# A change to a kernel

A Trainium2 kernel in raw Bass. Each change is traced through the code before it is run; then its result is given, and at the end why.

## The inputs

The reference program's inputs, by name, type and shape:

~~~text
x: float32 [6250, 256]
src: int32 [100000]
dst: int32 [100000]
edge_weight: float32 [100000]
L0_gnn_W_src: float32 [256, 256]
L0_gnn_gamma: float32 [256]
L0_gnn_beta: float32 [256]
L0_ffn_W1: float32 [256, 1024]
L0_ffn_b1: float32 [1024]
L0_ffn_Wg: float32 [1024, 8]
L0_ffn_bg: float32 [8]
L0_ffn_Wd: float32 [8, 1024, 256]
L0_ffn_bd: float32 [8, 256]
L1_gnn_W: float32 [256, 256]
L1_gnn_b: float32 [256]
L1_gnn_W1: float32 [256, 256]
L1_gnn_b1: float32 [256]
L1_gnn_W2: float32 [256, 256]
L1_gnn_b2: float32 [256]
L1_ffn_Wg: float32 [256, 8]
L1_ffn_bg: float32 [8]
L1_ffn_bias: float32 [8]
L1_ffn_W1: float32 [8, 256, 512]
L1_ffn_b1: float32 [8, 512]
L1_ffn_W2: float32 [8, 512, 256]
L1_ffn_b2: float32 [8, 256]
~~~

## The kernel

This version passes the check below. Parts that the changes do not touch are left out, as marked.

~~~python
import numpy as np
import concourse.bass as bass
from concourse import mybir
from concourse.bass import IndirectOffsetOnAxis, ds
F32 = mybir.dt.float32
I32 = mybir.dt.int32
U16 = mybir.dt.uint16
U32 = mybir.dt.uint32
BF16 = mybir.dt.bfloat16
ALU = mybir.AluOpType
ACT = mybir.ActivationFunctionType
AX = mybir.AxisListType
ENG = mybir.EngineType
P = 128
N = 6250
D = 256
T = -(-N // P)
LAST = N - (T - 1) * P
KD = D // P
NE = 100000
CH = -(-NE // P)
EC = CH
EL = NE - (P - 1) * EC
ITEMS = CH + T - 1
IJ = -(-ITEMS // P)
AW = D + 1
# ... lines 27 to 35 left out
GC = 5
# ... lines 37 to 43 left out
HOTS = 8
# ... lines 45 to 47 left out
RING = 12
NCB = 3
G7 = 7
G2 = 2
PER_TILE = -(-ITEMS // T)
MARGIN = 10
STEP = 3
HEADS = -(-T // G2)
# ... lines 56 to 64 left out
    def then(self, instruction):
        instruction.then_inc(self.done, 1)
        self.n += 1
        self.engine.wait_ge(self.done, self.n)
def build(nc, x, src, dst, edge_weight, g0_w, g0_gamma, g0_beta, f0_w1, f0_b1, f0_wg, f0_bg, f0_wd,
# ... lines 70 to 72 left out
    sem = nc.alloc_semaphore
    vs = Steps(nc, v, "vector_step_done")
    sort_steps = Steps(nc, v, "sort_step_done")
    def view(reg, off, n, dt=F32, parts=P):
        size = 2 if dt in (BF16, U16) else 4
        v32 = reg[0:parts, off // 4:(off + n * size) // 4]
        return v32 if dt == F32 else v32.bitcast(dt)
    def small(name, n, dt=F32):
        return nc.alloc_sbuf_tensor(name, [P, n], dt)
# ... lines 82 to 85 left out
    X = nc.alloc_sbuf_tensor("x_rows", [P, T, D], F32)
# ... lines 87 to 89 left out
    R = nc.alloc_sbuf_tensor("ring_or_weights", [P, 4096], F32)
    rec_space = nc.alloc_sbuf_tensor("edge_records_by_src", [P, 3 * EC], F32)[:, :]
# ... lines 92 to 94 left out
    dloc = small("item_local_node", IJ * P)
    gidx = small("item_other_node", IJ * P, I32)
    wt = small("item_weight", IJ * P)
    iota = small("iota_row", P)
# ... lines 99 to 119 left out
    bank = [nc.alloc_psum_tensor(f"bank{k}", [P, 512], F32) for k in range(8)]
# ... lines 121 to 141 left out
    acc = view(C, 0, T * AW).rearrange("p (t a) -> p t a", a=AW)
    tail = 4 * T * AW
    kt1 = view(C, tail, EC, BF16)
    mask_e = view(C, tail + 1600, EC, BF16)
    ones_e = view(C, tail + 3200, EC, BF16)
    vals = view(C, tail + 3200, HC * PIECES, BF16).rearrange("p (e n) -> p e n", n=PIECES)
    scan_e = view(C, tail + 6144, EC)
    pos_e = view(C, tail + 9280, EC)
    lo_hot = view(C, tail + 12416, 2 * P).rearrange("p (n c) -> p n c", c=P)
    lo_tmp = view(C, tail + 13440, P)
    neg_lo = view(R, 4 * RING * AW, EC)
    kt1f = view(posr, 0, EC)
    idx1 = view(posr, 0, EC, I32)
    count_scratch = [mask_e, scan_e.bitcast(BF16)[:, 0:EC]]
    runs = view(R, 0, IJ * P * REC).rearrange("p (j e r) -> p j e r", j=IJ, r=REC)
    tb = view(R, 4 * IJ * P * REC, IJ)
    find_at = 4 * IJ * P * REC + 4 * IJ
    find_tmp = view(R, find_at, IJ * T).rearrange("p (j t) -> p j t", t=T)
    find_o = find_at + 4 * IJ * T
    i_first, i_int, i_end, kcount, i_shift = [view(R, find_o + 196 * n, T, I32 if n == 1 else F32) for n in range(5)]
    find_o += 196 * 5
# ... lines 163 to 170 stand in the diff
    row_hot = space(8192, 2 * GC * P, BF16).rearrange("p (b c k) -> p b c k", b=2, c=GC)
    lane_hot = space(10752, GC * LO, BF16).rearrange("p (c k) -> p c k", c=GC)
    spread = space(11392, 2 * GC * PIECES * LO, BF16).rearrange("p (b c n k) -> p b c n k", b=2, c=GC, n=PIECES)
    tile_hot = space(19072, 2 * HOTS * T).rearrange("p (b c t) -> p b c t", b=2, c=HOTS)
    hot_high = space(24576, ECP * HIGH, BF16).rearrange("p (e h) -> p e h", h=HIGH)
    hot_low = space(35584, ECP * LOW, BF16).rearrange("p (e l) -> p e l", l=LOW)
    low_of = space(48128, EC, BF16)
    same_col = view(R, 13312, P)
    row_digits = view(R, 13824, COLS)
    row_digit = view(R, 14272, HIGH)
    own_col = view(R, 14336, P)
    col_sums = view(R, 14848, LOW)
    by_digit = view(R, 14880, HIGH * LOW)
    def by_tile(off):
        return space(off, T * TG)
    own, total, first_at, first_row, rows = [by_tile(22208 + 3332 * n) for n in range(5)]
    whole = space(38868, T * TG, I32)
    rows_g, hit = space(38868, NGRP * T), space(38868, NGRP * T)
# ... lines 189 to 199 left out
    runs2 = view(R, 0, IJ * P * 2).rearrange("p (j e r) -> p j e r", j=IJ, r=2)
    local_int = space(0, IJ * P, I32)
    w0 = view(rec_space, 4 * (2 * EC + NGRP), KD * D).rearrange("p (k n) -> p k n", k=KD)
# ... lines 203 to 206 left out
    w1a = view(R, 0, KD * HID0).rearrange("p (k n) -> p k n", k=KD)
    row_t = view(C, tail + 12416, 2 * D).rearrange("p (n a) -> p n a", n=2)
    wd = view(C, 0, E0 * KH0 * D)
    logits = view(dloc, 0, T * 8).rearrange("p (t e) -> p t e", e=8)
    probs = view(dloc, 4 * T * 8, T * 8).rearrange("p (t e) -> p t e", e=8)
    best = view(gidx[:, :].bitcast(F32), 0, T * 8).rearrange("p (t e) -> p t e", e=8)
    best_at = gidx[:, T * 8:2 * T * 8].rearrange("p (t e) -> p t e", e=8)
    chosen = view(wt, 0, 2 * T)
    r_mask = view(wt, 8 * T, 2 * T)
    r_scan = view(wt, 16 * T, 2 * T)
    r_pos = view(wt, 24 * T, 2 * T)
    r_ones = view(wt, 32 * T, 2 * T)
    r_cnt = view(wt, 40 * T, 8)
    r_off = view(wt, 40 * T + 32, 8)
    r_int = view(wt, 40 * T + 64, 8, I32)
    r_tiles = view(wt, 40 * T + 96, 8)
    r_end = view(wt, 40 * T + 128, 8)
    r_row = view(wt, 40 * T + 160, SLOTS1)
    from_row = view(wt, 40 * T + 160 + 4 * SLOTS1, SLOTS1, I32)
    gate_row = view(dloc, 64 * T, SLOTS1, I32)
    to_row = view(wt, 40 * T + 160 + 8 * SLOTS1, SLOTS1, I32)
# ... lines 228 to 232 left out
    hr = space(6144, 3 * HID0).rearrange("p (n h) -> p n h", h=HID0)
    ht = space(18432, 2 * HID0).rearrange("p (n h) -> p n h", h=HID0)
    b1b = space(26624, HID0)
    wg0 = space(30720, KH0 * 8).rearrange("p (k e) -> p k e", e=8)
    bg0 = space(30720 + 256, 8)
    bd = view(R, 8192, E0 * D)
    red = view(wt, 0, T)
    NG = 4
    hg = space(0, NG * HID0).rearrange("p (n h) -> p n h", h=HID0)
    ys = space(30720, 4 * D).rearrange("p (n d) -> p n d", d=D)
    dm = view(wt, 0, T)
    gcn_w = [view(rec_space, 2048 * n, KD * D).rearrange("p (k n) -> p k n", k=KD) for n in range(3)]
    b2_b = view(rec_space, 6144, D)
    wg1 = view(rec_space, 7168, KD * 8).rearrange("p (k e) -> p k e", e=8)
    bg1 = view(rec_space, 7232, 8)
    bias1 = view(rec_space, 7264, 8)
    def pair(n):
# ... lines 250 to 255 stand in the diff
    best_at1 = space(45056, T * 8, I32).rearrange("p (t e) -> p t e", e=8)
    pairs = [(a, min(G2, T - a)) for a in range(0, T, G2)]
    GROUPS = T // G7
    w1e = view(C, 0, E1 * KD * HID1)
    w2e = view(C, 4 * E1 * KD * HID1, E1 * KH1 * D)
    b1e = view(R, 0, E1 * HID1)
    b2e = view(rec_space, 0, E1 * D)
    gate_t = space(41984, P, F32, 2 * T)
    NX = 5
    xg = space(0, NX * D).rearrange("p (n d) -> p n d", d=D)
    xt3 = space(5120, 3 * D).rearrange("p (n d) -> p n d", d=D)
    h1 = space(8192, 2 * HID1).rearrange("p (n h) -> p n h", h=HID1)
    h1t = space(12288, 2 * HID1).rearrange("p (n h) -> p n h", h=HID1)
    ys1 = space(16384, 4 * D).rearrange("p (n d) -> p n d", d=D)
    NGATE = RING - NX
    slot_gate = space(20480, NGATE).rearrange("p (n o) -> p n o", o=1)
    pads_set, x_padded, consts_begun, consts_made = sem("pads_set"), sem("x_padded"), sem("consts_begun"), sem("consts_made")
    dst_loaded, next_loaded, src_loaded, w_loaded = [sem(f"edge_{k}_loaded") for k in ("dst", "next", "src", "weight")]
    records_made, ready0, fall_known = sem("records_made"), sem("positions_begun"), sem("fall_known")
    counted, ends_summed = sem("counted"), sem("ends_summed")
    fall_summed, placed0, ordered0 = sem("fall_summed"), sem("placed0"), sem("sort_scatters")
    records_copied = sem("records_copied")
    bn_made, bn_used, var_ready, rooted = sem("bn_stats_made"), sem("bn_stats_used"), sem("variance_ready"), sem("rooted")
    shift_ready, applied_v, applied_s = sem("shift_ready"), sem("normed_by_vector"), sem("normed_by_scalar")
    table_written = sem("table_written")
    cf_ready, cf_turned = sem("item_tiles"), sem("item_tiles_turned")
# ... lines 282 to 288 stand in the diff
    lo_done, hi_done, deg_done, neg_lo_made, lo_abs = sem("lo_done"), sem("hi_done"), sem("deg_done"), sem("neg_lo_made"), sem("lo_abs")
    agg1_ready, placed1, first_done = sem("ones_columns_set"), sem("placed1"), sem("first_layer_summed")
    zeroed, ends_out, hots_in = sem("items_zeroed"), sem("ends_out"), sem("hots_set")
    spread_made, spread_summed, rows_merged, rows_stored = [sem(f"spread_{n}") for n in ("made", "summed", "merged", "stored")]
    records_in, normed_again = sem("item_records_loaded"), sem("normed_again")
    edge_scattered = [sem(f"edge_scatters{k}") for k in range(4)]
    w_in, f0_in = sem("gnn0_weights_loaded"), sem("ffn0_weights_loaded")
    rows_turned, turned_copied, prod_made, prod_out, rst_made, pilot_summed = [sem(n) for n in (
        "rows_turned", "rows_copied", "product_made", "product_out", "rst_made", "pilot_summed")]
    centered, squared, var_summed = sem("centered"), sem("squared"), sem("var_summed")
    bn_var, bn_root, wd_in, bn_applied = sem("bn_var"), sem("bn_root"), sem("experts0_loaded"), sem("bn_applied")
    x_in, x_tr, xt_in, h_made, biased, gelud, h_tr, ht_s, ht_v, lg_mm, lg_out = [sem(f"ffn0_{n}") for n in (
        "normed", "x_turned", "x_copied", "h_made", "biased", "gelu", "h_turned", "ht_by_scalar", "ht_by_vector",
        "logits_made", "logits_out")]
    hid_stored = [sem(f"hidden_stored{k}") for k in range(3)]
    sm_in, sm_exp = sem("softmax_shifted"), sem("softmax_exp")
    r_counted, r_summed, r_ready, r_lo, r_hi, r_hi_g, r_used, routed = [sem(f"route_{n}") for n in (
# ... lines 306 to 312 left out
    (scaled, a_tr, a_in, b_mm, b_in, c_mm, c_in, x_mm, x_out, applied2, g_tr, g_in, g_mm, g_out, best_done) = [
        sem(f"head_{n}") for n in ("scaled", "sums_turned", "sums_in", "b_made", "b_in", "c_made", "c_in", "x_made",
                                   "x_out", "normed", "n_turned", "n_in", "gate_made", "gate_out", "best_done")]
# ... lines 316 to 342 left out
    def begin_scalar():
        for k, (a, b) in enumerate(X_PARTS):
            s.dma_start(X[:, a:b, :], x[a * P:b * P, :].rearrange("(t p) d -> p t d", p=P)).then_inc(hid_stored[k], 16)
        s.wait_ge(x_padded, 1)
        s.dma_start(X[0:LAST, T - 1, :], x[(T - 1) * P:N, :]).then_inc(hid_stored[2], 16)
    def make_records_scalar():
# ... lines 349 to 352 left out
        s.activation(rec0[:, :, 0], raw_dst, ACT.Copy)
        s.activation(rec0[:, :, 1], raw_src, ACT.Copy).then_inc(records_made, 1)
        s.activation(rec1[:, :, 1], raw_w, ACT.Copy).then_inc(records_made, 1)
    def digits_vector():
# ... lines 357 to 362 left out
        v.tensor_tensor(hot_high[:, 0:EC, :],
                        iota[:, 0:HIGH * LOW].rearrange("p (h l) -> p h l", l=LOW)[:, :, 0].unsqueeze(1).broadcast_to([P, EC, HIGH]),
                        high_of.unsqueeze(2).broadcast_to([P, EC, HIGH]), ALU.is_equal)
        v.tensor_tensor(hot_low[:, 0:EC, :], iota[:, 0:LOW].unsqueeze(1).broadcast_to([P, EC, LOW]),
                        low_of.unsqueeze(2).broadcast_to([P, EC, LOW]), ALU.is_equal).then_inc(counted, 1)
# ... lines 368 to 374 left out
    def keep_own_columns():
        vs.then(v.tensor_reduce(row_digit[0:COLS], row_digits[0:COLS].rearrange("p (c h) -> p h c", h=HIGH), AX.X, ALU.add))
        v.wait_ge(ends_summed, 1)
        vs.then(v.tensor_tensor(own_col[0:COLS], bank[4][0:COLS, 0:P], same_col[0:COLS], ALU.mult))
        vs.then(v.tensor_reduce(col_sums[0:COLS], own_col[0:COLS].rearrange("p (c l) -> p l c", l=LOW), AX.X, ALU.add))
        v.tensor_tensor(by_digit[0:COLS].rearrange("p (h l) -> p h l", l=LOW),
                        row_digit[0:COLS].unsqueeze(2).broadcast_to([COLS, HIGH, LOW]),
                        col_sums[0:COLS].unsqueeze(1).broadcast_to([COLS, HIGH, LOW]), ALU.mult).then_inc(counted, 1)
# ... lines 383 to 390 left out
    def place_by_dst(t):
        sort_steps.then(v.tensor_scalar(mask_e, kt0, float(t), None, ALU.is_equal))
        sort_steps.then(v.tensor_tensor_scan(scan_e, ones_e, mask_e, offs[:, t:t + 1], ALU.mult, ALU.add))
        sort_steps.then(v.copy_predicated(pos_e, mask_e.bitcast(U16), scan_e))
    def begin_vector():
# ... lines 396 to 399 left out
        v.memset(X[:, T - 1, :], 0.0).then_inc(x_padded, 1)
# ... lines 401 to 405 left out
        v.memset(view(C, raw_end, (4 * T * AW - raw_end) // 4), 0.0).then_inc(consts_begun, 1)
    def order_vector():
        v.wait_ge(next_loaded, EDGES)
        vs.then(v.tensor_tensor(falls, raw_dst, raw_next, ALU.is_gt))
        v.tensor_reduce(small_f[:, :], falls, AX.X, ALU.max).then_inc(fall_known, 1)
# ... lines 411 to 417 left out
        with v.If(is_unordered > 0):
            for t in range(T):
                sort_steps.then(v.tensor_scalar(mask_e, kt0, float(t), None, ALU.is_equal, ALU.add, accum_out=offs[:, t:t + 1]))
# ... lines 421 to 434 left out
    def begin_gpsimd():
        g.iota(iota[:, :], pattern=[[1, P]], base=0, channel_multiplier=0, allow_small_or_imprecise_dtypes=True)
        g.iota(row_id[:, :], pattern=[[P, 2 * T]], base=1, channel_multiplier=1, allow_small_or_imprecise_dtypes=True)
# ... lines 438 to 452 left out
        g.iota(pos_e, pattern=[[1, EC]], base=NE - EL, channel_multiplier=0,
# ... lines 454 to 470 left out
    def norm_stats(a, b):
        at = {}
        for t in range(a, b + 1):
            if t < b:
                if bn["n"] >= 4:
                    v.wait_ge(bn_used, bn["n"] - 3)
                v.bn_stats(stats[:, bn["n"] % 4, :], X[:, t, :]).then_inc(bn_made, 1)
                at[t] = bn["n"]
                bn["n"] += 1
            if t > a:
                v.wait_ge(bn_made, at[t - 1] + 1)
                v.bn_aggr(mv[:, t - 1, :], stats[:, at[t - 1] % 4, :]).then_inc(bn_used, 1)
# ... lines 483 to 497 left out
    def norm_apply(t, to):
        return v.tensor_scalar(to, X[:, t, :], mv[:, t, 0:1], rstd[:, t:t + 1], ALU.subtract, ALU.mult)
# ... lines 500 to 509 left out
    def norm_tiles_scalar(k, to, group0, before):
        for n in range(GROUPS + 1):
# ... lines 512 to 514 left out
            if n:
                a = (n - 1) * G7
                s.wait_ge(shift_ready, k * GROUPS + n)
                for t in range(a + 1, a + G7):
                    s.activation(to[:, t, 0:D], X[:, t, :], ACT.Identity, bias=shift[:, t:t + 1],
# ... lines 520 to 528 left out
    def find_items_vector(k):
# ... lines 530 to 541 left out
        else:
            vs.then(v.tensor_copy(i_end, incl[:, :]))
            vs.then(v.tensor_scalar(i_int.bitcast(F32), iota[:, 0:T], float(PER_TILE), float(PER_TILE + MARGIN),
                                    ALU.mult, ALU.add))
            vs.then(v.tensor_tensor(i_int.bitcast(F32), i_end, i_int.bitcast(F32), ALU.is_gt))
            v.tensor_reduce(late[:, :], i_int.bitcast(F32), AX.X, ALU.max).then_inc(late_known, 1)
            v.wait_ge(late_known, 1)
        vs.then(v.tensor_tensor(find_tmp, i_end.unsqueeze(1).broadcast_to([P, IJ, T]),
                                item_plus_one.unsqueeze(2).broadcast_to([P, IJ, T]), ALU.is_lt))
        vs.then(v.tensor_reduce(ti, find_tmp, AX.X, ALU.add))
        if k == 0:
            vs.then(v.tensor_tensor(find_tmp, iota[:, 0:T].unsqueeze(1).broadcast_to([P, IJ, T]),
                                    ti.unsqueeze(2).broadcast_to([P, IJ, T]), ALU.is_equal))
            vs.then(v.tensor_tensor(find_tmp, find_tmp, i_shift.unsqueeze(1).broadcast_to([P, IJ, T]), ALU.mult))
            vs.then(v.tensor_reduce(cf, find_tmp, AX.X, ALU.add))
# ... lines 557 to 560 left out
        v.tensor_scalar(cf, ti, float(T - 1), float(AW), ALU.min, ALU.mult).then_inc(cf_ready, 1)
# ... lines 562 to 566 left out
    def gather_runs():
        g.wait_ge(runs_known, 1)
        by_run = rec_d.rearrange("(c e) r -> c (e r)", e=P)
        for j in range(IJ):
            g.indirect_dma_start(view(R, j * P * REC * 4, P * REC), None, by_run,
                                 IndirectOffsetOnAxis(ap=ci[:, j:j + 1], axis=0)).then_inc(runs_in, 16)
    FIELDS = (1, 0)
    def take_items_vector():
        v.wait_ge(runs_in, 16 * IJ)
        v.tensor_tensor(runs[:, :, :, 0], runs[:, :, :, 0], tb.unsqueeze(2).broadcast_to([P, IJ, P]),
                        ALU.subtract).then_inc(local_made, 1)
        for n, f in enumerate(FIELDS):
            v.wait_ge(turned, n + 1)
            for j in range(0, IJ, 4):
                cols = slice(j * P, min(IJ, j + 4) * P)
                read = bank[4 + 2 * n + j // 4][:, 0:cols.stop - cols.start]
                if f == 0:
                    v.tensor_copy(dloc[:, cols], read).then_inc(fields_out_v, 1)
                else:
                    v.tensor_scalar(gidx[:, cols], read, float(T * P - 1), None, ALU.min).then_inc(fields_out_v, 1)
# ... lines 587 to 595 left out
    def load_records_sync():
        rec = item_d[0:IJ * P * P, :].rearrange("(j p e) r -> p j (e r)", p=P, e=P)
        y.dma_start(view(R, 0, IJ * P * 2).rearrange("p (j w) -> p j w", j=IJ), rec).then_inc(records_in, 16)
    def take_records_tensor():
        m.wait_ge(records_in, 16)
        for f in range(2):
            for j in range(IJ):
                last = m.transpose(bank[2 + 2 * f + j // 4][:, j % 4 * P:(j % 4 + 1) * P], runs2[:, j, :, f], ident[:, :])
            last.then_inc(turned, 1)
    def take_weights_scalar():
        s.wait_ge(turned, 4)
        for j in range(0, IJ, 4):
            cols = slice(j * P, min(IJ, j + 4) * P)
            s.activation(wt[:, cols], bank[4 + j // 4][:, 0:cols.stop - cols.start],
                         ACT.Copy).then_inc(fields_out_s, 1)
    def take_records_vector():
        v.wait_ge(turned, 3)
        for j in range(0, IJ, 4):
            cols = slice(j * P, min(IJ, j + 4) * P)
            v.tensor_copy(gidx[:, cols], bank[2 + j // 4][:, 0:cols.stop - cols.start]).then_inc(fields_out_v, 1)
        v.wait_ge(fields_out_v, 6)
        vs.then(v.tensor_scalar(local_int, gidx[:, :], P - 1, None, ALU.bitwise_and))
        v.tensor_scalar(gidx[:, :], gidx[:, :], 7, None, ALU.arith_shift_right).then_inc(fields_out_v, 1)
# ... lines 619 to 637 stand in the diff
            v.wait_ge(added, l * ITEMS + i)
# ... lines 639 to 655 stand in the diff
            if i:
                add_sums(l, i - 1, width, nbank, regs)
        add_sums(l, ITEMS - 1, width, nbank, regs)
# ... lines 659 to 670 stand in the diff
            m.matmul(bank[i % nbank][:, 0:width], lhsT=hot,
                     rhs=ring[:, i % RING, 0:width], start=True, stop=True).then_inc(sum_made, 1)
            beside(i)
    def aggregate_gpsimd(l, table, beside):
        g.wait_ge(fields_out_v, (2, 7)[l])
        g.wait_ge(turned, (2, 4)[l])
        g.wait_ge(table_written, 16 * GROUPS * (l + 1))
        for i in range(ITEMS):
            if i >= RING:
                g.wait_ge(sum_made, l * ITEMS + i - RING + 1)
            g.indirect_dma_start(ring[:, i % RING, 0:D], None, table,
                                 IndirectOffsetOnAxis(ap=gidx[:, i:i + 1], axis=0)).then_inc(ring_in[i % RING], 16)
            beside(i)
    def tile_hots(b):
        n = min(HOTS, EC - b * HOTS)
        cols = slice(b * HOTS, b * HOTS + n)
        if b >= 2:
            v.wait_ge(deg_done, (b - 1) * HOTS)
        hot = tile_hot[:, b % 2, 0:n, :]
        vs.then(v.tensor_tensor(hot, iota[:, 0:T].unsqueeze(1).broadcast_to([P, n, T]),
                                kt1f[:, cols].unsqueeze(2).broadcast_to([P, n, T]), ALU.is_equal))
        v.tensor_tensor(hot, hot, rec1[:, cols, 1].unsqueeze(2).broadcast_to([P, n, T]), ALU.mult).then_inc(hi_done, 1)
    def count_sources(t):
        near, far = mask_e[:, 0:HC], mask_e[:, HC:EC]
        vs.then(v.tensor_scalar(near, kt1[:, 0:HC], float(t), None, ALU.is_equal))
        v.tensor_reduce(tg(own)[:, t, 0:NGRP], near.rearrange("p (g e) -> p g e", e=GW1), AX.X, ALU.add)
        vs.then(v.tensor_scalar(far, kt1[:, HC:EC], float(t), None, ALU.is_equal, ALU.add,
                                accum_out=tg(own)[:, t, NGRP:TG]))
    HALF = T * TG - 512
    def sum_sources():
# ... lines 701 to 706 left out
        vs.then(v.tensor_reduce(tot[:, :], tg(total), AX.X, ALU.add))
    def first_places():
# ... lines 709 to 714 left out
        vs.then(v.tensor_tensor(tg(first_at), tg(first_at), tile_shift.unsqueeze(2).broadcast_to([P, T, TG]), ALU.add))
# ... lines 716 to 729 left out
    def rows_in_group():
        vs.then(v.tensor_tensor(row0_g, row0_g, rows_g, ALU.subtract))
        vs.then(v.tensor_copy(group0, gt(row0_g)[:, :, 0]))
        vs.then(v.tensor_tensor(gt(row0_g), gt(row0_g), group0.unsqueeze(2).broadcast_to([P, NGRP, T]), ALU.subtract))
        vs.then(v.tensor_tensor(gt(gap_g), tg(first_row)[:, :, 0:NGRP].rearrange("p t g -> p g t"), gt(row0_g), ALU.subtract))
    def rows_by_partition():
# ... lines 736 to 739 left out
        vs.then(v.tensor_reduce(row_shift, gt(hit), AX.X, ALU.add))
        v.scalar_tensor_tensor(row_at, row_shift, -1.0, row_id[:, 0:1].broadcast_to([P, NGRP]), ALU.add,
# ... lines 742 to 754 left out
    def place_by_src(t):
        v.tensor_scalar(mask_e, kt1, float(t), None, ALU.is_equal)
# ... lines 757 to 764 left out
    def spread_edges(b):
        cols = slice(b * GC, (b + 1) * GC)
        if b >= 2:
            v.wait_ge(spread_summed, b - 1)
        v.tensor_tensor(row_hot[:, b % 2, :, :], iota[:, :].unsqueeze(1).broadcast_to([P, GC, P]),
                        row_of[:, cols].unsqueeze(2).broadcast_to([P, GC, P]), ALU.is_equal)
        vs.then(v.tensor_tensor(lane_hot, iota[:, 0:LO].unsqueeze(1).broadcast_to([P, GC, LO]),
                                lane_of[:, cols].unsqueeze(2).broadcast_to([P, GC, LO]), ALU.is_equal))
        v.tensor_tensor(spread[:, b % 2, :, :, :], lane_hot.unsqueeze(2).broadcast_to([P, GC, PIECES, LO]),
                        vals[:, cols, :].unsqueeze(3).broadcast_to([P, GC, PIECES, LO]), ALU.mult).then_inc(spread_made, 1)
# ... lines 775 to 786 left out
    def beside_first_vector(i):
        if i % HOTS == 4 and (i // HOTS + 1) * HOTS < EC:
            tile_hots(i // HOTS + 1)
# ... lines 790 to 822 left out
    def beside_first_scalar(i):
# ... lines 824 to 827 left out
        s.activation(lo_tmp, iota[:, :], ACT.Abs, bias=neg_lo[:, i:i + 1]).then_inc(lo_abs, 1)
        s.wait_ge(lo_abs, i + 1)
        s.activation(lo_hot[:, i % 2, :], lo_tmp, ACT.Relu, bias=1.0, scale=-1.0).then_inc(lo_done, 1)
    def beside_first_tensor(i):
        j = i - 1
        if 0 <= j < EC:
            m.wait_ge(lo_done, j + 1)
            m.wait_ge(hi_done, j // HOTS + 1)
            m.matmul(bank[7][:, 0:T], lhsT=lo_hot[:, j % 2, :], rhs=tile_hot[:, j // HOTS % 2, j % HOTS, :],
# ... lines 837 to 878 left out
    def first_norm_scalar(n):
        if n < GROUPS:
            norm_root(n + 1, n * G7, n * G7 + G7)
        if n:
            a = (n - 1) * G7
            s.wait_ge(shift_ready, n)
            for t in range(a + 1, a + G7):
                s.activation(XNt[:, t, :], X[:, t, :], ACT.Identity, bias=shift[:, t:t + 1],
                             scale=rstd[:, t:t + 1]).then_inc(applied_s, 1)
            for t in range(a, a + G7):
# ... lines 889 to 891 left out
                s.activation(row_t[:, t % 2, :], bank[t % 2][:, 0:D], ACT.Copy).then_inc(turned_copied, 1)
                if t >= 1:
                    product_out_scalar(t - 1)
    def product_out_scalar(u):
        s.wait_ge(prod_made, u + 1)
        s.activation(XNt[:, u, :], bank[2 + u % 2][:, 0:D], ACT.Copy).then_inc(prod_out, 1)
# ... lines 898 to 909 left out
    def row_product_tensor(u):
# ... lines 911 to 913 left out
        for k in range(KD):
            last = m.matmul(bank[2 + u % 2][:, 0:D], lhsT=row_t[:, u % 2, k * P:(k + 1) * P],
                            rhs=w0[:, k, :], start=k == 0, stop=k == KD - 1)
        last.then_inc(prod_made, 1)
    def source_fields_vector():
# ... lines 919 to 931 left out
        v.memset(ring[:, :, D:AW], 1.0).then_inc(neg_lo_made, 1)
    def first_vector():
# ... lines 934 to 953 left out
        aggregate_vector(0, AW, 4, beside_first_vector)
# ... lines 955 to 968 left out
    def first_tensor():
# ... lines 970 to 986 left out
        aggregate_tensor(0, AW, 4, beside_first_tensor)
    def first_gpsimd():
        gather_runs()
        g.wait_ge(neg_lo_made, 1)
        g.iota(pos_e, pattern=[[1, EC]], base=IJ * P * P - EL, channel_multiplier=0,
# ... lines 992 to 1010 left out
    def acc_tiles_under(e):
        return min(T, -(-(e + 1) * KH0 * D // AW)) if e * KH0 * D < T * AW else 0
# ... lines 1013 to 1025 left out
    def transpose_rows(rows, to):
        for k in range(rows.shape[1] // P):
            last = m.transpose(to[:, k * P:(k + 1) * P], rows[:, k * P:(k + 1) * P], ident[:, :])
        return last
# ... lines 1030 to 1042 left out
    def bn_scalar():
        s.wait_ge(first_done, 1)
        for t in range(T + 2):
            if t < T:
                if t >= 4:
                    s.wait_ge(rst_made, t - 3)
                s.activation(ln_row[:, t % 4, :], X[:, t, :], ACT.Identity, bias=shift[:, t:t + 1],
# ... lines 1050 to 1059 left out
    def bn_vector():
# ... lines 1061 to 1083 left out
        vs.then(v.tensor_tensor(part, part, scale_b.unsqueeze(1).broadcast_to([P, G7, D]), ALU.mult))
        vs.then(v.tensor_tensor(part, part, bias_b.unsqueeze(1).broadcast_to([P, G7, D]), ALU.add))
        v.scalar_tensor_tensor(X[:, 0:G7, :], part, 0.0, X[:, 0:G7, :], ALU.max, ALU.add).then_inc(bn_applied, G7)
# ... lines 1087 to 1091 left out
    def bn_tile(t):
# ... lines 1093 to 1095 left out
        v.scalar_tensor_tensor(X[:, t, :], row, 0.0, X[:, t, :], ALU.max, ALU.add).then_inc(bn_applied, 1)
# ... lines 1097 to 1108 left out
    def ffn0_vector():
        v.wait_ge(f0_in, 80)
        left = G7
        for t in range(T + 3):
# ... lines 1113 to 1119 left out
            if 0 <= u < T:
# ... lines 1121 to 1123 left out
                for half in range(2):
                    cols = slice(half * 512, half * 512 + 512)
                    v.wait_ge(h_made, 2 * u + half + 1)
                    v.tensor_tensor(hr[:, u % 3, cols], bank[2 + half][:, :], b1b[:, cols], ALU.add).then_inc(biased, 1)
# ... lines 1128 to 1141 left out
    def ffn0_scalar():
        rooted_groups = 1
        for t in range(T + 2):
# ... lines 1145 to 1147 left out
            if t < T:
# ... lines 1149 to 1151 left out
                s.activation(xt[:, t % 2, :], bank[t % 2][:, 0:D], ACT.Copy).then_inc(xt_in, 1)
            u = t - 1
            if 0 <= u < T:
                for half in range(2):
                    cols = slice(half * 512, half * 512 + 512)
                    s.wait_ge(biased, 2 * u + half + 1)
                    s.activation(hr[:, u % 3, cols], hr[:, u % 3, cols], ACT.Gelu).then_inc(gelud, 1)
            u = t - 2
            if 0 <= u < T:
# ... lines 1161 to 1163 left out
                s.activation(ht[:, u % 2, 0:512], bank[4][:, :], ACT.Copy).then_inc(ht_s, 1)
    def ffn0_tensor():
        m.wait_ge(f0_in, 80)
        for t in range(T + 3):
# ... lines 1168 to 1173 left out
            if 0 <= u < T:
                m.wait_ge(xt_in, u + 1)
                for half in range(2):
                    if u >= 1:
                        m.wait_ge(biased, 2 * u + half - 1)
                    cols = slice(half * 512, half * 512 + 512)
                    for k in range(KD):
                        last = m.matmul(bank[2 + half][:, :], lhsT=xt[:, u % 2, k * P:(k + 1) * P], rhs=w1a[:, k, cols],
                                        start=k == 0, stop=k == KD - 1)
# ... lines 1183 to 1203 left out
    def choose0_vector():
        vs.then(v.tensor_reduce(red, logits, AX.X, ALU.max))
        v.tensor_tensor(probs, logits, red.unsqueeze(2).broadcast_to([P, T, 8]), ALU.subtract).then_inc(sm_in, 1)
        v.wait_ge(sm_exp, 1)
        vs.then(v.tensor_reduce(red, probs, AX.X, ALU.add))
        vs.then(v.reciprocal(red, red))
        vs.then(v.tensor_tensor(probs, probs, red.unsqueeze(2).broadcast_to([P, T, 8]), ALU.mult))
# ... lines 1211 to 1218 left out
    def route_vector(l, ncol, slots, row, on_gpsimd):
        vs.then(v.memset(r_ones, 1.0))
        for e in range(8):
            vs.then(v.tensor_scalar(r_mask[:, 0:ncol], chosen[:, 0:ncol], float(e), None, ALU.is_equal, ALU.add,
# ... lines 1223 to 1232 left out
        for e in range(8):
            vs.then(v.tensor_scalar(r_mask[:, 0:ncol], chosen[:, 0:ncol], float(e), None, ALU.is_equal))
# ... lines 1235 to 1243 left out
        for c in range(ncol):
            if c >= 4:
                v.wait_ge(r_used, l * T + c - 3)
            v.tensor_scalar(lo_row[:, c % 4, :], iota[:, :], r_pos[:, c:c + 1], row_id[:, c:c + 1],
                            ALU.is_equal, ALU.mult).then_inc(r_lo, 1)
            if c not in on_gpsimd:
                v.tensor_scalar(hi_row[:, c % 4, 0:slots], iota[:, 0:slots], r_mask[:, c:c + 1], None,
                                ALU.is_equal).then_inc(r_hi, 1)
        cmp = gidx[0:1, 0:slots * 8].bitcast(F32).rearrange("p (i e) -> p i e", e=8)
        vs.then(v.tensor_tensor(cmp, r_end[0:1].unsqueeze(1).broadcast_to([1, slots, 8]),
                                iota[0:1, 0:slots].unsqueeze(2).broadcast_to([1, slots, 8]), ALU.is_le))
        vs.then(v.tensor_reduce(r_row[0:1, 0:slots], cmp, AX.X, ALU.add))
# ... lines 1256 to 1259 left out
        vs.then(v.tensor_scalar(empty, got, 0.0, beyond, ALU.is_equal, ALU.mult))
# ... lines 1261 to 1280 left out
    def route_gpsimd(l, slots, on_gpsimd):
        g.wait_ge(r_ready, l + 1)
        for c in on_gpsimd:
            if c >= 4:
                g.wait_ge(r_used, l * T + c - 3)
            g.tensor_scalar(hi_row[:, c % 4, 0:slots], iota[:, 0:slots], r_mask[:, c:c + 1], None,
                            ALU.is_equal).then_inc(r_hi_g, 1)
# ... lines 1288 to 1313 left out
    def moe0_scalar():
        for i in range(SLOTS0):
# ... lines 1316 to 1318 left out
            s.activation(ht[:, i % 2, 0:512], bank[2 * (i % 2)][:, :], ACT.Copy).then_inc(e_ht_s, 1)
# ... lines 1320 to 1372 left out
    def combine(n):
# ... lines 1374 to 1376 left out
        for t in range(G7):
            last = v.scalar_tensor_tensor(X[:, n * G7 + t, :], buf[:, t, :], gate[:, n * G7 + t:n * G7 + t + 1],
                                          X[:, n * G7 + t, :], ALU.mult, ALU.add)
# ... lines 1380 to 1402 left out
        norm_tiles_scalar(1, acc, 2 * GROUPS, lambda n: combine_loads_by(s, n))
        take_weights_scalar()
    def second_table_sync():
        wait_scattered_rows(y)
        y.wait_ge(deg_inv, 1)
        y.wait_ge(e_mm, SLOTS0)
        norm_tiles_sync(1, acc, lambda n: combine_loads_by(y, n))
        for k in range(4):
            y.wait_ge(edge_scattered[k], 16 * len(range(k, EC - HC, 4)))
        load_records_sync()
        for w_sb, w in zip(gcn_w, (g1_w, g1_w1, g1_w2)):
            y.dma_start(w_sb, w.rearrange("(k p) n -> p k n", p=P)).then_inc(gw_in, 16)
        y.dma_start(b2_b, g1_b2.partition_broadcast(P)).then_inc(gw_in, 16)
        y.dma_start(bcol[:, 0:2], g1_b.rearrange("(k p) -> p k", p=P), allow_slow_non_contiguous=True).then_inc(gw_in, 16)
        y.dma_start(bcol[:, 2:4], g1_b1.rearrange("(k p) -> p k", p=P), allow_slow_non_contiguous=True).then_inc(gw_in, 16)
        y.dma_start(wg1, f1_wg.rearrange("(k p) e -> p k e", p=P)).then_inc(gw_in, 16)
        y.dma_start(bg1, f1_bg.partition_broadcast(P)).then_inc(gw_in, 16)
# ... lines 1420 to 1432 stand in the diff
        def heads(i):
# ... lines 1434 to 1440 stand in the diff
                    last = v.max(best1[:, t, :], logits1[:, t, :])
                last.then_inc(best_done, 1)
                v.wait_ge(best_done, 2 * gi + 1)
                for t in range(a, a + n):
                    last = v.max_index(best_at1[:, t, :].bitcast(U32), best1[:, t, :], logits1[:, t, :])
                last.then_inc(best_done, 1)
            for gi in due(when, 7, i):
                a, n = pairs[gi]
                v.wait_ge(rooted, group[gi])
                v.reciprocal(rstd[:, a:a + n], rstd[:, a:a + n]).then_inc(head_steps, 1)
                v.wait_ge(head_steps, gi + 1)
                if gi >= 3:
                    v.wait_ge(g_tr, gi - 2)
                    v.wait_ge(hid_stored[gi % 3], 16 * (hid_stores(gi % 3) + gi // 3))
                for j in range(n):
                    last = norm_apply(a + j, norm2[:, gi % 3, j, :])
                last.then_inc(applied2, 1)
# ... lines 1458 to 1464 stand in the diff
            for gi in due(when, 2, i):
                a, n = pairs[gi]
                v.wait_ge(a_tr, gi + 1)
# ... lines 1468 to 1474 stand in the diff
                    v.wait_ge(added, ITEMS + min(i - 1, ITEMS))
                for t in range(a, a + n):
                    last = v.tensor_scalar(acc[:, t, 0:D], acc[:, t, 0:D], deg[:, t:t + 1], None, ALU.mult)
                last.then_inc(scaled, 1)
        def beside(i):
            if i == 16:
                v.tensor_tensor(bg1, bg1, bias1, ALU.add).then_inc(bias_added, 1)
                v.wait_ge(bias_added, 1)
            if i >= 20 and i % 8 == 0 and (i - 20) // 8 < T:
                t = (i - 20) // 8
# ... lines 1485 to 1491 stand in the diff
        bn["n"], bn["groups"] = start_n, start_groups
        return ends
    bias_added, head_steps = sem("bias_added"), sem("head_rstd")
    def second_scalar(when):
        for i in range(head_ends(when)):
            for gi in due(when, 8, i):
                a, n = pairs[gi]
# ... lines 1499 to 1505 stand in the diff
            for gi in due(when, 4, i):
                a, n = pairs[gi]
                s.wait_ge(c_mm, gi + 1)
# ... lines 1509 to 1515 stand in the diff
                a, n = pairs[gi]
                s.wait_ge(b_mm, gi + 1)
# ... lines 1518 to 1524 stand in the diff
        def product(bk, w_sb, frm, n):
            for c in range(KD):
                for k in range(KD):
                    last = m.matmul(bk[:, c * G2 * P:c * G2 * P + n * P], lhsT=w_sb[:, k, c * P:(c + 1) * P],
                                    rhs=frm[:, k, 0:n * P], start=k == 0, stop=k == KD - 1)
            return last
        def heads(i):
# ... lines 1532 to 1584 stand in the diff
        for gi in range(HEADS):
            a, n = pairs[gi]
            y.wait_ge(applied2, gi + 1)
            y.dma_start(tab2[a * P:(a + n) * P, :].rearrange("(t p) d -> p t d", p=P),
                        norm2[:, gi % 3, 0:n, :]).then_inc(hid_stored[gi % 3], 16)
            y.wait_ge(x_out, gi + 1)
            if a + n < T:
                y.dma_start(out[a * P:(a + n) * P, :].rearrange("(t p) d -> p t d", p=P),
                            X[:, a:a + n, :]).then_inc(x_stored, 16)
            else:
                y.dma_start(out[(T - 1) * P:N, :], X[0:LAST, T - 1, :]).then_inc(x_stored, 16)
    def by_lateness(engine, eng, program):
        engine.wait_ge(gw_in, GW)
        engine.wait_ge(late_known, 1)
        is_late = reg_values(eng, late[0:1, 0:1], 1)[0]
        with engine.If(is_late > 0):
            program(when_late)
        with engine.Else():
            ends = program(when_on_time)
        return ends
    def ffn1_sync():
        y.wait_ge(best_done, 2 * HEADS)
        y.wait_ge(g_mm, HEADS)
        y.wait_ge(g_in, HEADS)
        y.wait_ge(added, ITEMS + ITEMS)
        for e in range(E1):
            y.dma_start(w1e[:, e * KD * HID1:(e + 1) * KD * HID1].rearrange("p (k n) -> p k n", k=KD),
# ... lines 1612 to 1619 left out
    def ffn1_vector():
# ... lines 1621 to 1631 left out
        route_vector(1, 2 * T, SLOTS1, KD * HID1, ON_GPSIMD)
        v.wait_ge(ew_in, EW)
        regs = {}
        for i in range(SLOTS1 + 1):
            if i < SLOTS1:
                if i % 4 == 0:
                    regs[i // 4] = reg_values(ENG.DVE, texp[0:1, i:i + min(4, SLOTS1 - i)], 7 * KD * HID1)
# ... lines 1639 to 1641 left out
                v.tensor_tensor(h1[:, i % 2, :], bank[2 + i % 2][:, :],
                                b1e[:, ds(regs[i // 4][i % 4] // KD, HID1)], ALU.add).then_inc(biased, 1)
# ... lines 1644 to 1655 left out
    def ffn1_scalar():
# ... lines 1657 to 1659 left out
        s.activation(gate_t, bank[3][0:2 * T, 0:P], ACT.Copy).then_inc(gates_copied, 1)
        for i in range(SLOTS1 + 2):
            if i < SLOTS1:
# ... lines 1663 to 1665 left out
                s.activation(xt3[:, i % 3, :], bank[i % 2][:, 0:D], ACT.Copy).then_inc(xt_in, 1)
# ... lines 1667 to 1672 left out
    def ffn1_tensor():
# ... lines 1674 to 1681 left out
        for i in range(SLOTS1 + 1):
            slot_rows_transposed(i + 1)
            if i < SLOTS1 and i % 4 == 0:
                regs[i // 4] = reg_values(ENG.PE, texp[0:1, i:i + min(4, SLOTS1 - i)], 7 * KD * HID1)
# ... lines 1686 to 1691 left out
            if i < SLOTS1:
# ... lines 1693 to 1695 left out
                for k in range(KD):
                    last = m.matmul(bank[2 + i % 2][:, :], lhsT=xt3[:, i % 3, k * P:(k + 1) * P],
                                    rhs=w1e[:, ds(regs[i // 4][i % 4] + k * HID1, HID1)], start=k == 0, stop=k == KD - 1)
# ... lines 1699 to 1812 left out
~~~

## The check

Each version is built for the chip and then run in the instruction-level simulator with its race detector on. The run must end, and the outputs must be finite and agree with the reference within bounds. A version can fail by a data race, a semaphore race, a deadlock, NaN or inf, wrong values, a read of memory that it has not written, or a refusal by the build. The simulator fills memory that was never written with NaN and refuses most reads of bytes that still belong to an earlier tile.

## Change 1, to the kernel above

~~~diff
--- before.py
+++ after.py
@@ -163,8 +163,6 @@
     ti, cf = [view(R, find_o + 28 * n, IJ) for n in range(2)]
     ci = view(R, find_o + 28 * 2, IJ, I32)
     ring = view(R, 0, RING * AW).rearrange("p (n a) -> p n a", a=AW)
-    after_ring = 4 * RING * AW
-    onehot = view(R, after_ring, 4 * P).rearrange("p (n c) -> p n c", c=P)
     def space(off, n, dt=F32, parts=P):
         return view(XN, off, n, dt, parts)
     hot1 = space(0, 2 * HOTS * P).rearrange("p (n c) -> p n c", c=P)
@@ -250,6 +248,7 @@
         return space(2048 * n, KD * G2 * P).rearrange("p (k n) -> p k n", k=KD)
     at_b, bt_b, ct_b = [pair(0), pair(1)], [pair(2), pair(3)], [pair(4), pair(5)]
     xt2 = space(12288, 2 * G2 * D).rearrange("p (n a) -> p n a", n=2)
+    hot2 = space(24576, 2 * HOTS * P).rearrange("p (n c) -> p n c", c=P)
     norm2 = space(16384, 3 * G2 * D).rearrange("p (n t d) -> p n t d", n=3, d=D)
     logits1 = space(40960, T * 8).rearrange("p (t e) -> p t e", e=8)
     best1 = space(43008, T * 8).rearrange("p (t e) -> p t e", e=8)
@@ -282,7 +281,7 @@
     runs_known, runs_in = sem("runs_known"), sem("runs_gathered")
     local_made, turned = sem("local_made"), sem("records_turned")
     fields_out_v, fields_out_s = sem("fields_out_v"), sem("fields_out_s")
-    hot_made, sum_made, added = sem("onehot_made"), sem("rows_summed"), sem("added")
+    sum_made, added = sem("rows_summed"), sem("added")
     ring_in = [sem(f"ring{k}") for k in range(RING)]
     def ring_loads(l, k):
         return l * len(range(k, ITEMS, RING))
@@ -619,19 +618,21 @@
         v.tensor_copy(dloc[:, :], local_int).then_inc(fields_out_v, 1)
         v.wait_ge(fields_out_v, 8)
         v.wait_ge(fields_out_s, 2)
-    def one_hots(b):
+    HOT_BATCHES = -(-ITEMS // HOTS)
+    def one_hots(l, b):
         n = min(HOTS, ITEMS - b * HOTS)
+        cols = slice(b * HOTS, b * HOTS + n)
         if b >= 2:
-            v.wait_ge(sum_made, (b - 1) * HOTS)
-        at = b % 2 * HOTS
-        v.tensor_tensor(hot1[:, at:at + n, :], iota[:, :].unsqueeze(1).broadcast_to([P, n, P]),
-                        dloc[:, b * HOTS:b * HOTS + n].unsqueeze(2).broadcast_to([P, n, P]),
-                        ALU.is_equal).then_inc(hots_in, 1)
-    def one_hot(i):
-        if i >= 4:
-            v.wait_ge(sum_made, ITEMS + i - 3)
-        v.tensor_scalar(onehot[:, i % 4, :], iota[:, :], dloc[:, i:i + 1], wt[:, i:i + 1],
-                        ALU.is_equal, ALU.mult).then_inc(hot_made, 1)
+            v.wait_ge(sum_made, l * ITEMS + (b - 1) * HOTS)
+        hot = (hot1, hot2)[l][:, b % 2 * HOTS:b % 2 * HOTS + n, :]
+        equal = v.tensor_tensor(hot, iota[:, :].unsqueeze(1).broadcast_to([P, n, P]),
+                                dloc[:, cols].unsqueeze(2).broadcast_to([P, n, P]), ALU.is_equal)
+        if l == 0:
+            equal.then_inc(hots_in, 1)
+        else:
+            equal.then_inc(hots_in, 1)
+            v.wait_ge(hots_in, HOT_BATCHES + 2 * b + 1)
+            v.tensor_tensor(hot, hot, wt[:, cols].unsqueeze(2).broadcast_to([P, n, P]), ALU.mult).then_inc(hots_in, 1)
     def add_sums(l, i, width, nbank, regs):
         v.wait_ge(sum_made, l * ITEMS + i + 1)
         if i:
@@ -639,17 +640,11 @@
         into = view(C, 0, T * AW)[:, ds(regs[i // 8][i % 8], width)]
         v.tensor_tensor(into, bank[i % nbank][:, 0:width], into, ALU.add).then_inc(added, 1)
     def aggregate_vector(l, width, nbank, beside):
-        if l:
-            one_hot(0)
-            one_hot(1)
-        else:
-            one_hots(0)
+        one_hots(l, 0)
         regs = {}
         for i in range(ITEMS):
-            if l and i + 2 < ITEMS:
-                one_hot(i + 2)
-            if not l and i % HOTS == 1 and (i // HOTS + 1) * HOTS < ITEMS:
-                one_hots(i // HOTS + 1)
+            if i % HOTS == 1 and (i // HOTS + 1) * HOTS < ITEMS:
+                one_hots(l, i // HOTS + 1)
             beside(i)
             if i % 8 == 0:
                 regs[i // 8] = reg_values(ENG.DVE, toff[i // P:i // P + 1, i % P:i % P + min(8, ITEMS - i)], (T - 1) * AW)
@@ -659,12 +654,8 @@
         v.wait_ge(added, l * ITEMS + ITEMS)
     def aggregate_tensor(l, width, nbank, beside):
         for i in range(ITEMS):
-            if l:
-                m.wait_ge(hot_made, i + 1)
-                hot = onehot[:, i % 4, :]
-            else:
-                m.wait_ge(hots_in, i // HOTS + 1)
-                hot = hot1[:, i % (2 * HOTS), :]
+            m.wait_ge(hots_in, HOT_BATCHES + 2 * (i // HOTS) + 2 if l else i // HOTS + 1)
+            hot = (hot1, hot2)[l][:, i % (2 * HOTS), :]
             m.wait_ge(ring_in[i % RING], 16 * (ring_loads(l, i % RING) + i // RING + 1))
             if i >= nbank:
                 m.wait_ge(added, l * ITEMS + i - nbank + 1)
@@ -1420,13 +1411,14 @@
         y.dma_start(bias1, f1_bias.partition_broadcast(P)).then_inc(gw_in, 16)
     GW = 16 * 9
     def when_late(gi, n):
-        return ITEMS + gi + n
+        return ITEMS + 12 * gi + n
     def when_on_time(gi, n):
-        return PER_TILE * min(T, G2 * (gi + 1)) + MARGIN + 1 + STEP * n
+        return PER_TILE * G2 * (gi + 1) + MARGIN + 1 + STEP * n
     def due(when, n, i):
         return [gi for gi in range(HEADS) if when(gi, n) == i]
     def head_ends(when):
         return 1 + max(when(gi, n) for gi in range(HEADS) for n in range(11))
+    SUM_BANKS, PING, PONG = 6, bank[6], bank[7]
     def second_vector(when):
         start_n, start_groups = bn["n"], bn["groups"]
         group = {}
@@ -1434,7 +1426,7 @@
             for gi in due(when, 10, i):
                 a, n = pairs[gi]
                 v.wait_ge(g_mm, gi + 1)
-                v.tensor_tensor(logits1[:, a:a + n, :], bank[7][:, 0:n * 8].rearrange("p (t e) -> p t e", e=8),
+                v.tensor_tensor(logits1[:, a:a + n, :], PONG[:, 0:n * 8].rearrange("p (t e) -> p t e", e=8),
                                 bg1.unsqueeze(1).broadcast_to([P, n, 8]), ALU.add).then_inc(g_out, 1)
                 v.wait_ge(g_out, gi + 1)
                 for t in range(a, a + n):
@@ -1458,7 +1450,7 @@
             for gi in due(when, 6, i):
                 a, n = pairs[gi]
                 v.wait_ge(x_mm, gi + 1)
-                v.tensor_tensor(X[:, a:a + n, :], bank[5][:, 0:n * D].rearrange("p (t d) -> p t d", d=D),
+                v.tensor_tensor(X[:, a:a + n, :], PONG[:, 0:n * D].rearrange("p (t d) -> p t d", d=D),
                                 X[:, a:a + n, :], ALU.add).then_inc(x_out, 1)
                 v.wait_ge(x_out, gi + 1)
                 group[gi] = norm_stats(a, a + n)
@@ -1468,7 +1460,7 @@
                 if gi >= 2:
                     v.wait_ge(b_mm, gi - 1)
                 v.tensor_copy(at_b[gi % 2][:, :, 0:n * P],
-                              bank[2][:, :].rearrange("p (k n) -> p k n", k=KD)[:, :, 0:n * P]).then_inc(a_in, 1)
+                              PING[:, :].rearrange("p (k n) -> p k n", k=KD)[:, :, 0:n * P]).then_inc(a_in, 1)
             for gi in due(when, 0, i):
                 a, n = pairs[gi]
                 if i:
@@ -1485,7 +1477,7 @@
                 v.tensor_tensor(X[:, t, :], X[:, t, :], b2_b, ALU.add).then_inc(bias_added, 1)
                 v.wait_ge(bias_added, t + 2)
             heads(i)
-        aggregate_vector(1, D, 2, beside)
+        aggregate_vector(1, D, SUM_BANKS, beside)
         for i in range(ITEMS, head_ends(when)):
             heads(i)
         ends = bn["n"], bn["groups"]
@@ -1499,7 +1491,7 @@
                 s.wait_ge(g_tr, gi + 1)
                 if gi >= 2:
                     s.wait_ge(g_mm, gi - 1)
-                s.activation(xt2[:, gi % 2, 0:n * D], bank[6][:, 0:n * D], ACT.Copy).then_inc(g_in, 1)
+                s.activation(xt2[:, gi % 2, 0:n * D], PING[:, 0:n * D], ACT.Copy).then_inc(g_in, 1)
             for gi in due(when, 6, i):
                 a, n = pairs[gi]
                 norm_root(3 * GROUPS + gi + 1, a, a + n)
@@ -1509,7 +1501,7 @@
                 if gi >= 2:
                     s.wait_ge(x_mm, gi - 1)
                 for c in range(KD):
-                    last = s.activation(ct_b[gi % 2][:, c, 0:n * P], bank[4][:, c * G2 * P:c * G2 * P + n * P],
+                    last = s.activation(ct_b[gi % 2][:, c, 0:n * P], PING[:, c * G2 * P:c * G2 * P + n * P],
                                         ACT.Relu, bias=bcol[:, 2 + c:3 + c])
                 last.then_inc(c_in, 1)
             for gi in due(when, 3, i):
@@ -1518,7 +1510,7 @@
                 if gi >= 2:
                     s.wait_ge(c_mm, gi - 1)
                 for c in range(KD):
-                    last = s.activation(bt_b[gi % 2][:, c, 0:n * P], bank[3][:, c * G2 * P:c * G2 * P + n * P],
+                    last = s.activation(bt_b[gi % 2][:, c, 0:n * P], PONG[:, c * G2 * P:c * G2 * P + n * P],
                                         ACT.Identity, bias=bcol[:, c:c + 1])
                 last.then_inc(b_in, 1)
     def second_tensor(when):
@@ -1532,53 +1524,46 @@
             for gi in due(when, 9, i):
                 a, n = pairs[gi]
                 m.wait_ge(g_in, gi + 1)
-                if gi >= 1:
-                    m.wait_ge(g_out, gi)
+                m.wait_ge(x_out, gi + 1)
                 for j in range(n):
                     for k in range(KD):
-                        last = m.matmul(bank[7][:, j * 8:(j + 1) * 8],
+                        last = m.matmul(PONG[:, j * 8:(j + 1) * 8],
                                         lhsT=xt2[:, gi % 2, j * D + k * P:j * D + (k + 1) * P],
                                         rhs=wg1[:, k, :], start=k == 0, stop=k == KD - 1)
                 last.then_inc(g_mm, 1)
             for gi in due(when, 8, i):
                 a, n = pairs[gi]
                 m.wait_ge(applied2, gi + 1)
-                if gi >= 1:
-                    m.wait_ge(g_in, gi)
                 for j in range(n):
-                    last = transpose_rows(norm2[:, gi % 3, j, :], bank[6][:, j * D:(j + 1) * D])
+                    last = transpose_rows(norm2[:, gi % 3, j, :], PING[:, j * D:(j + 1) * D])
                 last.then_inc(g_tr, 1)
             for gi in due(when, 5, i):
                 a, n = pairs[gi]
                 m.wait_ge(c_in, gi + 1)
-                if gi >= 1:
-                    m.wait_ge(x_out, gi)
                 for j in range(n):
                     for k in range(KD):
-                        last = m.matmul(bank[5][:, j * D:(j + 1) * D], lhsT=ct_b[gi % 2][:, k, j * P:(j + 1) * P],
+                        last = m.matmul(PONG[:, j * D:(j + 1) * D], lhsT=ct_b[gi % 2][:, k, j * P:(j + 1) * P],
                                         rhs=gcn_w[2][:, k, :], start=k == 0, stop=k == KD - 1)
                 last.then_inc(x_mm, 1)
             for gi in due(when, 4, i):
                 m.wait_ge(b_in, gi + 1)
-                if gi >= 1:
-                    m.wait_ge(c_in, gi)
-                product(bank[4], gcn_w[1], bt_b[gi % 2], pairs[gi][1]).then_inc(c_mm, 1)
+                product(PING, gcn_w[1], bt_b[gi % 2], pairs[gi][1]).then_inc(c_mm, 1)
             for gi in due(when, 3, i):
                 m.wait_ge(a_in, gi + 1)
                 if gi >= 1:
-                    m.wait_ge(b_in, gi)
-                product(bank[3], gcn_w[0], at_b[gi % 2], pairs[gi][1]).then_inc(b_mm, 1)
+                    m.wait_ge(g_out, gi)
+                product(PONG, gcn_w[0], at_b[gi % 2], pairs[gi][1]).then_inc(b_mm, 1)
             for gi in due(when, 1, i):
                 a, n = pairs[gi]
                 m.wait_ge(scaled, gi + 1)
                 if gi >= 1:
-                    m.wait_ge(a_in, gi)
+                    m.wait_ge(g_in, gi)
                 for k in range(KD):
                     for j in range(n):
-                        last = m.transpose(bank[2][:, (k * G2 + j) * P:(k * G2 + j + 1) * P],
+                        last = m.transpose(PING[:, (k * G2 + j) * P:(k * G2 + j + 1) * P],
                                            acc[:, a + j, k * P:(k + 1) * P], ident[:, :])
                 last.then_inc(a_tr, 1)
-        aggregate_tensor(1, D, 2, heads)
+        aggregate_tensor(1, D, SUM_BANKS, heads)
         for i in range(ITEMS, head_ends(when)):
             heads(i)
     def second_sync(when):
~~~

### Trace

**1. Hunks in order.**
- `after_ring` and `onehot` (4 slots in `R`) are removed.
- `hot2 = space(24576, 2 * HOTS * P)` is added in `XN`.
- Semaphore `hot_made` is removed.
- `one_hots(l, b)` serves both layers, on `hots_in`, `sum_made`, `dloc`, `wt`; `one_hot` is gone.
- `aggregate_vector` uses batches for both layers.
- `aggregate_tensor` has a new wait on `hots_in` and a new operand.
- `when_late` spaces heads by 12; `when_on_time` drops `min(T, ...)`; `SUM_BANKS, PING, PONG = 6, bank[6], bank[7]`.
- Vector, scalar and tensor head steps move from banks 2 to 7 onto `PING` and `PONG`, with changed waits.
- Layer 1 sums rotate over six banks.

**2. Constants.** T = 49, ITEMS = 782 + 48 = 830, PER_TILE = 17, HEADS = 25, HOT_BATCHES = 104, RING = 12. Printed lines no longer name `onehot`, `after_ring` or `hot_made`.

**3. Does the count on `hots_in` fit?** Layer 0 calls b = 0, then b = `i // HOTS + 1` at i = 1, 9, ..., 817; i = 817 gives b = 103 with 824 < 830. That is 104 increments. In layer 1, batch 0 raises it to 105, `v.wait_ge(hots_in, HOT_BATCHES + 2 * b + 1)` waits for 105, and the multiply gives 106. PE asks `HOT_BATCHES + 2 * (i // HOTS) + 2`: 106 for i = 0 to 7, 108 for i = 8, and 104 + 206 + 2 = 312 for i = 824 to 829. Batch 103 ends at 104 + 208 = 312. The conditional parses as whole sum or `i // HOTS + 1`. Only Vector increments it on printed lines, so each value has one meaning.

**4. Can a batch overwrite a one-hot still in use?** Batch b writes the slots of b - 2, whose last item is 8(b-2)+7. The wait `sum_made >= l * ITEMS + (b - 1) * HOTS` is exactly that item's completion. For b = 2 in layer 1: 838, items 0 to 7. PE reads `i % 16`, which is `b % 2 * 8` plus the offset. The last batch has n = 6 and items 824 to 829 at 103 % 2 * 8 = 8 to 13. The multiply in place follows a completion wait, as the Trainium skill's VectorE page requires for a same-engine read after write.

**5. Are `wt` and `dloc` ready?** `take_records_vector` ends with `v.wait_ge(fields_out_v, 8)` and `v.wait_ge(fields_out_s, 2)`; the scalar makes two increments (j = 0, 4). Both come before batch 0 in Vector order. Both multiply operands are [P, n, 128] fp32 in SBUF.

**6. Does `hot2` collide with live bytes?** It spans 24576 to 32768. Layer 1 neighbours: `at_b` to `ct_b` 0 to 12288, `xt2` to 16384, `norm2` 16384 + 6144 = 22528, then `logits1` at 40960. None overlaps. The latest earlier tenants are the tail of `ht` (to 26624), `b1b` (26624 to 30720), `wg0`, `bg0` and `ys` (30720 to 34816). `ht` was read by PE for products whose results reached `ys`; `ys` was read by the scatter DMAs. `second_table_sync` begins with `wait_scattered_rows(y)` and `y.wait_ge(e_mm, SLOTS0)`, and only later loads the records whose transposes (`turned`) Vector waits on before batch 0. That chain closes PE and DMA reads. The combine buffer's place is left out; Vector itself reads it before. After aggregation, `xg` and `gate_t` do not reach this range, and Vector has passed `added`.

**7. Six sum banks at the start.** Items 2 to 5 write banks 2 to 5 without an `added` wait. Those banks just held the record transposes: 2 and 3 read by Vector, 4 and 5 by scalar. Could PE overwrite bank 4 before `take_weights_scalar` reads it? PE first needs `hots_in` 106, and Vector issues batch 0 only after `fields_out_s` 2 and `fields_out_v` 8. Both readers have completed, so no collision. From i = 6, `added >= 830 + i - 5` means item i - 6 has been read out: for i = 6, item 0; for i = 829, item 823.

**8. Do heads of different pairs overlap on the two shared banks?** On time, pair gi has n = 0 at 34gi + 45 and n = 10 at 34gi + 75; pair gi + 1 begins at 34gi + 79. Pair 23 ends at 857 and pair 24 begins at 861, since the `min` is gone. Late: 12gi + 10 precedes 12(gi + 1). So each PE queue order is steps 1, 3, 4, 5, 8, 9 of one pair, then the next.

**9. PING.** a (1) read by Vector, c (4) read by scalar, g transposes (8) read by scalar.
- Step 1 waits `g_in >= gi`, the previous pair's last reader.
- Step 4 has no wait on `a_in` of its own, but step 3 on the same queue waited `a_in >= gi + 1`.
- Step 8 lost its `g_in` wait; step 5 already waited `c_in >= gi + 1`, and step 1 waited `g_in`.

Each overwrite follows its reader's completion.

**10. PONG.** b (3) read by scalar, x (5) read by Vector, logits (9) read by Vector.
- Step 3 waits `g_out >= gi`.
- Step 5 follows step 4's wait `b_in >= gi + 1`.
- Step 9 waits `x_out >= gi + 1`, new and needed.

Consecutive groups in one bank finish before the next `start=True`, so the cleared bits of the PSUM page harm no open sum: in `product`, c = 0 closes before c = 1.

**11. First use of the two banks.** Pair 0's step 1 follows `scaled`, which Vector issues after its earlier bank readings. Could an earlier scalar read of bank 7 remain? Vector had already waited on `fields_out_s` 2, and scalar ran `take_weights_scalar` after its earlier work; the queue is FIFO. Closed.

**12. Deadlock.** Vector at i = 8k + 1 waits for 8k sums. Matmul 8k - 1 needs `added` 830 + 8k - 6, and Vector already issued add 8k - 1 in trip 8k. PE heads up to trip 8k - 2 wait only on Vector heads at least one step earlier. PE step 9 needs Vector step 6; step 3 of gi needs Vector step 10 of gi - 1, both earlier in Vector order. Late, 12gi + 3 against 12(gi - 1) + 10 also runs forward. Scalar steps 3, 4 and 8 match the PE steps they await, and step 6 the Vector step.

**13. Are sums complete when scaled?** `late` is 0 when the end of tile t is at most 17t + 27. For tile 2gi + 1 that is 34gi + 44. Step 0 at 34gi + 45 waits `added` 830 + i - 1 = 830 + 34gi + 44. Exact. Pair 24 at 861 waits for all 830. The `b2_b` addition reaches tile 2gi + 1 at 28 + 16gi, before x at 34gi + 63.

**14. Into the next phase.** `ffn1_sync` waits `best_done`, `g_mm`, `g_in` and every `added` before reusing `acc`. The last PONG reader is Vector's logits step; PE's routing lines are left out, though the counts they read (`r_cnt`) come from Vector after it.

**15. Weighing.** No fault was found. The riskiest new access is the sum matmul into banks 4 and 5 just after the scalar reads them, closed by `v.wait_ge(fields_out_s, 2)` ahead of batch 0. The remaining doubt is unprinted use of `XN` between 24576 and 32768. The forecast is a pass.

Verdict before the run: it passes the check (chance of passing: 87 in 100).

### Result

The version passed the check. It also gave the right result on a Trainium2 chip.

## Why change 1 passed

A near version deadlocked:

~~~text
DeadlockException: Deadlock detected!
simulate(): machine quiescent with 18 timeline(s) still parked — deadlock:
  core 0 I-22393: parked on SemWait { wait: SyncWait { sync_type: semaphore, id: 100, ant_name: Some("vector_step_done"), wait_mode: sem_ge_imm, wait_value: Some(811), wait_reg: None }, receive_overhead_ns: 7 }
  core 0 I-360: parked on SemWait { wait: SyncWait { sync_type: semaphore, id: 237, ant_name: Some("head_normed"), wait_mode: sem_ge_imm, wait_value: Some(1), wait_reg: None }, receive_overhead_ns: 0 }
[cut]
~~~

From that version to this one:

~~~diff
--- before.py
+++ after.py
@@ -631,5 +631,6 @@
             equal.then_inc(hots_in, 1)
         else:
-            vs.then(equal)
+            equal.then_inc(hots_in, 1)
+            v.wait_ge(hots_in, HOT_BATCHES + 2 * b + 1)
             v.tensor_tensor(hot, hot, wt[:, cols].unsqueeze(2).broadcast_to([P, n, P]), ALU.mult).then_inc(hots_in, 1)
     def add_sums(l, i, width, nbank, regs):
@@ -654,5 +655,5 @@
     def aggregate_tensor(l, width, nbank, beside):
         for i in range(ITEMS):
-            m.wait_ge(hots_in, l * HOT_BATCHES + i // HOTS + 1)
+            m.wait_ge(hots_in, HOT_BATCHES + 2 * (i // HOTS) + 2 if l else i // HOTS + 1)
             hot = (hot1, hot2)[l][:, i % (2 * HOTS), :]
             m.wait_ge(ring_in[i % RING], 16 * (ring_loads(l, i % RING) + i // RING + 1))
@@ -1413,5 +1414,5 @@
         return ITEMS + 12 * gi + n
     def when_on_time(gi, n):
-        return PER_TILE * min(T, G2 * (gi + 1)) + MARGIN + 1 + STEP * n
+        return PER_TILE * G2 * (gi + 1) + MARGIN + 1 + STEP * n
     def due(when, n, i):
         return [gi for gi in range(HEADS) if when(gi, n) == i]
~~~

The weak place is that layer 1 is traced twice. `by_lateness` emits `program(when_late)` under `engine.If(is_late > 0)` and `program(when_on_time)` under `Else`, and only one runs. `Steps.then` does `self.n += 1` while tracing, so the near version's `vs.then(equal)`, 104 per copy, makes the `Else` copy wait for steps that only the late copy performs. This rule comes from the code.

The message fits: `vector_step_done` is parked at 811, and `head_normed` never reached 1, so not even pair 0 was normed. I-22393 is likely the wait after an `equal` in the `Else` copy; the message does not name it. The version here waits `HOT_BATCHES + 2 * b + 1`, which depends on `b` alone, so both copies expect the same values. PE's `HOT_BATCHES + 2 * (i // HOTS) + 2` matches the two increments per batch.

The near version held a second cycle, not run. With `min(T, ...)`, pair 24 started at 844, so PE at 847 would wait for `g_in` 24 before issuing pair 23's step 8 at 851, which feeds it. Without `min`, pair 24 starts at 861, after pair 23 ends at 857.

The trace in hindsight. The forecast was right. Step 3 carries it, with waits computed from `b` and `i`; step 8 closes the second cycle. Step 10 is wrong in one word: it calls the new `x_out` wait of head step 9 needed, but head step 8 on the same queue has already waited for `applied2`, which Vector raises only after its own `v.wait_ge(x_out, gi + 1)`, so the wait is redundant. Step 12 is wrong that PE heads wait only on Vector heads: `b_in`, `c_in` and `g_in` come from scalar. Neither changes the verdict. The gap is that no step sets the two traced copies against a counter kept while tracing, and step 15 ranks the scalar's bank reads as riskiest. Step 6 rested partly on a left-out combine buffer and an assumed chain from `ht` to `ys`; steps 11 and 14 also leaned on unprinted neighbours. The pass with the race detector on and the right result on the chip settle step 15's doubt about `XN` between 24576 and 32768 for the runs made.

To carry over. When a change adds waits to code that is traced once under `If` and again under `Else`, check that each awaited value is computed from loop indices or restored between copies, since a counter advanced while tracing also counts the copy that does not run. When pairs come to share banks, check that the last, shorter pair does not start before the one ahead has finished.
